# A change to a kernel

A Trainium2 kernel in raw Bass. Each change is traced through the code before it is run; then its result is given, and at the end why.

## The inputs

From the reference program:

~~~python
kernel_name = 'mk_decoder_postln_d1_seqx_r8_a6f1b9'
~~~

The reference program's inputs, by name, type and shape:

~~~text
x: float32 [4, 256, 512]
ctx_4096: float32 [4, 64, 512]
mask_1x1xSxS2_ff0: float32 [1, 1, 256, 64]
L0_attn_qkv_w: float32 [512, 1536]
L0_attn_qkv_b: float32 [1536]
L0_attn_out_w: float32 [512, 512]
L0_attn_out_b: float32 [512]
L0_xattn_q_proj_w: float32 [4096, 512]
L0_xattn_k_proj_w: float32 [1024, 512]
L0_xattn_v_proj_w: float32 [1024, 512]
L0_xattn_o_proj_w: float32 [512, 4096]
L0_xattn_q_norm_w: float32 [128]
L0_xattn_k_norm_w: float32 [128]
L0_ffn_gate_w: float32 [8, 512]
L0_ffn_base_w: float32 [512, 512]
L0_ffn_base_b: float32 [512]
L0_ffn_lora_A: float32 [8, 16, 512]
L0_ffn_lora_B: float32 [8, 512, 16]
~~~

## The kernel

This version passes the check below. Parts that the changes do not touch are left out, as marked.

~~~python
from contextlib import ExitStack
import concourse.bass as bass
from concourse import mybir
ALU = mybir.AluOpType
ACT = mybir.ActivationFunctionType
AX = mybir.AxisListType
F32 = mybir.dt.float32
F32R = mybir.dt.float32r
BF16 = mybir.dt.bfloat16
P = 128
B, SEQ, E = 4, 256, 512
NT = B * SEQ // P
KC = E // P
H, D = 32, 16
HQ = H // 4
NI = B * HQ
# ... lines 17 to 22 stand in the diff
KB = 1024
PASSES = ((0, 0), (0, 1), (1, 0))
assert MASK_A * MASK_B == 4 * MASK_VAL
def decoder_layer(nc, xT, x, ctxT, mask, wqkv, qkvb, wout, outb, wqT, wkT, wvT, woT, qn, kn,
                  gateT, baseT, baseb, loraAT, loraB, rope, ident, causal, order, out):
    with ExitStack() as ctx:
        base_at = 16512
        def at(name, kb, shape, dt):
            return nc.alloc_sbuf_tensor_at(name, shape, dt, offset=base_at + int(kb * KB))
        def sem(name):
            return ctx.enter_context(nc.semaphore(name))
        ps = ctx.enter_context(nc.psum_tensor("ps", [P, 8, 512], F32))
        KTx = at("KTx", 0, [P, XG, B * XS], F32)
        VTx = at("VTx", 8, [P, XG, B * XS], F32)
# ... lines 37 to 84 stand in the diff
        wxs = at("wxs", 88, [P, XR, 2, E], F32R)
        vwa = at("vwa", 104, [P, 2, 2, 2, E], F32R)
        vwb = at("vwb", 191, [P, 2, 2, 2, E], F32R)
# ... lines 88 to 104 left out
        fo = at("fo", 160, [P, 2, E], F32)
        fout = at("fout", 164, [P, 2, E], F32)
# ... lines 107 to 113 stand in the diff
        d_x = [sem(f"d_x{n}") for n in range(2)]
        d_xres = [sem(f"d_xres{n}") for n in range(2)]
        d_wq = [sem(f"d_wq{n}") for n in range(XR)]
        d_wx = [sem(f"d_wx{n}") for n in range(XR)]
        consts_ready, dve_consts = sem("consts_ready"), sem("dve_consts")
        ctx_hi, ctx_lo, kv_hi, kv_lo = map(sem, ("ctx_hi", "ctx_lo", "kv_hi", "kv_lo"))
        k_mm, k_sq, k_ms, k_r, k_nat, k_tr, k_done = map(
            sem, ("k_mm", "k_sq", "k_ms", "k_r", "k_nat", "k_tr", "k_done"))
# ... lines 122 to 132 stand in the diff
            sem, ("o_stat", "o_ve", "o_rstd", "x1_done", "x1_tr", "x1_hi", "x1_free", "y_init"))
        wq_hi, wq_lo, wx_hi, wx_lo = map(sem, ("wq_hi", "wq_lo", "wx_hi", "wx_lo"))
        q_mm, q_free, n_mm, n_row, n_tr, sx_mm = map(sem, ("q_mm", "q_free", "n_mm", "n_row", "n_tr", "sx_mm"))
        n_sb, n_r, p_scaled, p_masked, p_max, p_sub, p_exp, p_sum, p_rec, p_norm = map(
            sem, ("n_sb", "n_r", "p_scaled", "p_masked", "p_max", "p_sub", "p_exp", "p_sum", "p_rec", "p_norm"))
        xt_mm, xt_hi, xt_lo, z_hi, z_lo = map(sem, ("xt_mm", "xt_hi", "xt_lo", "z_hi", "z_lo"))
        vw_mm, vw_hi, vw_free, y_mm, y_add = map(sem, ("vw_mm", "vw_hi", "vw_free", "y_mm", "y_add"))
        b_hi, b_lo, f_stat, f_ve, f_rstd, f_x2, f_tr, f_hi, f_lo, f_bias = map(
            sem, ("b_hi", "b_lo", "f_stat", "f_ve", "f_rstd", "f_x2", "f_tr", "f_hi", "f_lo", "f_bias"))
        g_mm, g_sb, r_step, r_exp = map(sem, ("g_mm", "g_sb", "r_step", "r_exp"))
# ... lines 143 to 155 stand in the diff
            return (t + NT // 2) % NT if isinstance(t, int) else t - NT // 2
        def y_bank(c):
# ... lines 158 to 160 left out
        def _(sp):
            sp.dma_start(ctxraw[:], ctxT).then_inc(d_ctx, 16)
            for n in range(4):
# ... lines 164 to 171 stand in the diff
                        sp.dma_start(dst, src).then_inc(d_const, 16)
            for n in range(3):
                sp.dma_start(wraw[:, n], wqkv.rearrange("(k p) n -> p k n", p=P)[:, :, n * 512:(n + 1) * 512]
                             ).then_inc(d_w[n], 16)
# ... lines 176 to 192 stand in the diff
                sp.dma_start(wxraw[:, j], woT[j]).then_inc(d_wx[j], 16)
            with sp.Fori(1, NT // 2) as u:
# ... lines 195 to 201 stand in the diff
            def wq_load(g, j):
                sp.wait_ge(wq_lo, XR * g + j - (XR - 1))
                sp.wait_ge(wq_hi, XR * g + j - (XR - 1))
                sp.dma_start(wqraw[:, j], wqT[XR * g + j]).then_inc(d_wq[j], 16)
# ... lines 206 to 229 left out
        def _(pool):
            def minus(hi, lo, raw):
                return nc.gpsimd.tensor_tensor(lo, raw, hi.bitcast(F32), ALU.subtract)
# ... lines 233 to 251 left out
            for s in range(2):
                pool.wait_ge(d_x[s], 16)
                pool.wait_ge(x_hi, s + 1)
# ... lines 255 to 300 stand in the diff
            pool.wait_ge(wo_hi, 1)
# ... lines 302 to 307 stand in the diff
                    nc.gpsimd.tensor_tensor(xres[:, s], xres[:, s], outbs[:], ALU.add).then_inc(o_res, 1)
                    pool.wait_ge(o_ve, 2 * u + s + 1)
                    nc.gpsimd.tensor_tensor(small[:, 64 + s:65 + s], small[:, 62 + s:63 + s], mhalf[:, 0:1],
# ... lines 311 to 322 left out
            def less_max(h, j):
                pool.wait_ge(p_max, h + 1)
                nc.gpsimd.tensor_tensor(prob_of(j), prob_of(j), over(small[:, 88:96], XS),
                                        ALU.subtract).then_inc(p_sub, 1)
# ... lines 327 to 377 left out
            minus(gas[:, 0], gas[:, 1], garaw[:]).then_inc(b_lo, 1)
            def layer2(t, s):
                pool.wait_ge(f_ve, t + 1)
                nc.gpsimd.tensor_tensor(small[:, 162 + s:163 + s], small[:, 160 + s:161 + s], mhalf[:, 0:1],
                                        ALU.pow).then_inc(f_rstd, 1)
                pool.wait_ge(f_x2, t + 1)
                nc.gpsimd.tensor_tensor(yacc[:, t], x2c[:, s], basebs[:], ALU.add).then_inc(f_bias, 1)
            layer2(0, 0)
            layer2(1, 1)
            pool.wait_ge(b_hi, 2)
            minus(bases[:, 0], bases[:, 1], baseraw[:]).then_inc(b_lo, 1)
            with pool.Fori(1, NT // 2) as u:
# ... lines 390 to 397 left out
        def _(act):
            def copy(dst, src):
                return nc.scalar.activation(dst, src, ACT.Copy)
            act.sem_inc(q_free, 2)
            act.sem_inc(g_sb, 2)
            for u in range(4):
                act.wait_ge(k_mm, u + 1)
                for g in range(4):
                    act.wait_ge(k_sq, 4 * u + g)
                    nc.scalar.activation(junk[:], ps[:, u, g * XD:(g + 1) * XD], ACT.Square,
                                         accum_out=small[:, 4 * u + g:4 * u + g + 1]).then_inc(k_sq, 1)
            act.wait_ge(dve_consts, 1)
            for u in range(4):
                act.wait_ge(k_tr, u + 1)
# ... lines 412 to 440 stand in the diff
            def a_parts(u, s):
                t = 2 * u + s
                act.wait_ge(a_tr, t + 1)
                copy(aT[:, s, 0], heads(ps[:, 2 + s, :], 4)).then_inc(a_hi, 1)
            def x1_parts(u, s):
                t = 2 * u + s
                act.wait_ge(x1_tr, t + 1)
# ... lines 448 to 480 stand in the diff
            with act.Fori(1, NT // 2 - 1) as u:
                act.wait_ge(a_tr, 2 * u)
                a_copies(u, 1)
# ... lines 484 to 612 left out
        def _(dve):
            tt = nc.vector.tensor_tensor
            def high(hi, raw):
                return nc.vector.tensor_copy(hi, raw)
            def stats(src, at6, at2, step, n):
                nc.vector.bn_stats(small[:, at6:at6 + 6], src).then_inc(step, 1)
                dve.wait_ge(step, n + 1)
                dve.sem_inc(dve_passed, 1)
# ... lines 621 to 630 stand in the diff
            high(ctxs[:, 0], ctxraw[:]).then_inc(ctx_hi, 1)
            def kv_high(n):
                dve.wait_ge(d_kv[n], 16)
                high(kvs[:, n % 2, 0], kvraw[:, n]).then_inc(kv_hi, 1)
# ... lines 635 to 652 left out
            def x_high(u, s):
                dve.wait_ge(d_x[s], 16 * u + 16)
                high(xs[:, s, 0], xraw[:, s]).then_inc(x_hi, 1)
# ... lines 656 to 682 left out
            value_out(2)
            value_out(3)
# ... lines 685 to 701 stand in the diff
                    half = slice((1 - a) * D // 2, (2 - a) * D // 2)
                    own = slice(a * D // 2, (a + 1) * D // 2)
                    sin = ropes[:, s, 1, own].unsqueeze(1).broadcast_to([P, 2 * H, D // 2])
                    tt(rot[:, :, own], raw[:, :, half], sin, ALU.mult).then_inc(rope_step, 1)
                dve.wait_ge(rope_step, 4 * t + 2)
                for n in range(2):
                    cos = ropes[:, s, 0, :].unsqueeze(1).broadcast_to([P, H, D])
                    tt(qraw[:, n].rearrange("p (h d) -> p h d", d=D),
# ... lines 710 to 763 stand in the diff
            dve.wait_ge(wo_lo, 1)
# ... lines 765 to 770 left out
            def x1_low(t, s):
                dve.wait_ge(x1_hi, t + 1)
                own = bass.ds(t * P, P)
                tt(x1T[:, 1, :, own], heads(ps[:, 6 + s, :], 4), x1T[:, 0, :, own].bitcast(F32),
                   ALU.subtract).then_inc(x1_free, 1)
            def layer1a(t, s):
# ... lines 777 to 781 left out
                nc.vector.tensor_scalar(small[:, 62 + s:63 + s], small[:, 141 + 2 * s:142 + 2 * s], EPS, None,
                                        ALU.add).then_inc(o_ve, 1)
            def layer1b(t, s):
                dve.wait_ge(o_rstd, t + 1)
# ... lines 786 to 793 stand in the diff
            with dve.Fori(1, NT // 2) as u:
# ... lines 795 to 828 left out
            def xt_low(g, k):
                dve.wait_ge(xt_hi, 4 * g + k + 1)
                own = slice(4 * (k % 2), 4 * (k % 2) + 4)
                tt(pT[:, 1, k // 2, own, :], heads(ps[:, 4, :], 4), pT[:, 0, k // 2, own, :].bitcast(F32),
                   ALU.subtract).then_inc(xt_lo, 1)
            def vw_low(g, n):
                dve.wait_ge(vw_hi, 8 * g + n + 1)
                pair, head = n // 4, n % 4
                for d in range(2):
                    own = slice(XS * (head % 2), XS * (head % 2 + 1))
# ... lines 839 to 941 left out
            def x2_low(t, s):
                dve.wait_ge(f_hi, t + 1)
                own = bass.ds(t * P, P)
# ... lines 945 to 1037 left out
        def _(pe):
            mm = nc.tensor.matmul
            def product(dst, left, right):
                n = [(k, a, b) for k in range(KC) for a, b in PASSES]
                for at_, (k, a, b) in enumerate(n):
                    last = mm(dst, left(a, k), right(b, k), start=at_ == 0, stop=at_ == len(n) - 1)
# ... lines 1044 to 1051 stand in the diff
            for i, (a, b) in enumerate(((0, 0), (1, 0), (0, 1))):
                if i == 1:
# ... lines 1054 to 1065 left out
            for v in range(4):
# ... lines 1067 to 1069 left out
                for g in range(2):
                    own = slice((2 * (v % 2) + g) * XD, (2 * (v % 2) + g + 1) * XD)
# ... lines 1072 to 1075 left out
            for u in range(4):
                pe.wait_ge(k_nat, u + 1)
                if u >= 2:
                    pe.wait_ge(k_done, u - 1)
                for g in range(4):
# ... lines 1081 to 1095 stand in the diff
                    last = turn(ps[:, 2 + s, k * P:(k + 1) * P], attc[:, s, k * P:(k + 1) * P])
                last.then_inc(a_tr, 1)
            def out_product(t, s):
                pe.wait_ge(a_lo, t + 1)
                product(ps[:, 4 + s, :], lambda a, k: aT[:, s, a, k, :], lambda b, k: wos[:, b, k, :]
# ... lines 1101 to 1194 stand in the diff
                turn_att(2 * u, 0)
# ... lines 1196 to 1369 left out
def tables(np):
    half = D // 2
# ... lines 1372 to 1378 left out
def kernel(x, ctx_4096, mask_1x1xSxS2_ff0, L0_attn_qkv_w, L0_attn_qkv_b, L0_attn_out_w, L0_attn_out_b,
# ... lines 1380 to 1384 left out
    def chunks(w):
# ... lines 1386 to 1414 left out
~~~

## The check

Each version is built for the chip and then run in the instruction-level simulator with its race detector on. The run must end, and the outputs must be finite and agree with the reference within bounds. A version can fail by a data race, a semaphore race, a deadlock, NaN or inf, wrong values, a read of memory that it has not written, or a refusal by the build. The simulator fills memory that was never written with NaN and refuses most reads of bytes that still belong to an earlier tile.

## Change 1, to the kernel above

~~~diff
--- before.py
+++ after.py
@@ -17,6 +17,7 @@
 XH, XG, XD, XS = 32, 8, 128, 64
 XR = XH // XG
 NE, R = 8, 16
+KS = 3 * D + 5
 EPS = 1e-5
 MASK_VAL = -66504.0
 MASK_A, MASK_B = -1632.0, 163.0
@@ -37,48 +38,46 @@
         c0 = 16
         identf = at("identf", c0, [P, P], F32)
         maskx = at("maskx", c0 + 0.5, [P, 2, XS], F32)
-        outbs = at("outbs", c0 + 1, [P, E], F32)
-        basebs = at("basebs", c0 + 3, [P, E], F32)
-        causb = at("causb", c0 + 5, [P, P], BF16)
-        diagb = at("diagb", c0 + 6, [P, P], BF16)
-        ropes = at("ropes", c0 + 6.25, [P, 2, 2, D], F32)
-        mhalf = at("mhalf", c0 + 6.5625, [P, 8], F32)
-        wqn = at("wqn", c0 + 6.625, [P, 1], F32)
-        wkn = at("wkn", c0 + 6.6875, [P, 1], F32)
-        wqk = at("wqk", c0 + 6.75, [P, 1], F32)
-        orders = at("orders", c0 + 6.8125, [P, NE], F32)
-        small = at("small", c0 + 7, [P, 256], F32)
+        causb = at("causb", c0 + 1, [P, P], BF16)
+        diagb = at("diagb", c0 + 1.25, [P, P], BF16)
+        ropes = at("ropes", c0 + 1.5, [P, 2, 2, D], F32)
+        mhalf = at("mhalf", c0 + 1.75, [P, 8], F32)
+        orders = at("orders", c0 + 1.78125, [P, NE], F32)
+        wqn = at("wqn", c0 + 1.8125, [P, 1], F32)
+        wkn = at("wkn", c0 + 1.875, [P, 1], F32)
+        wqk = at("wqk", c0 + 1.9375, [P, 1], F32)
+        small = at("small", c0 + 2, [P, 256], F32)
         junk = at("junk", 207, [P, P], F32)
         ones = at("ones", 207.5, [P, 32], F32)
-        kvraw = at("kvraw", 142, [P, 4, KC, 512], F32)
+        ctxraw = at("ctxraw", 20, [P, KC, B * XS], F32)
+        knat = at("knat", 24, [P, 4, 512], F32)
+        causf = at("causf", 32, [P, P], F32)
+        kvraw = at("kvraw", 110, [P, 4, KC, 512], F32)
+        wraw = at("wraw", 142, [P, 3, KC, 512], F32)
+        ctxs = at("ctxs", 166, [P, 2, KC, B * XS], F32R)
         kvs = at("kvs", 174, [P, 2, 2, KC, 512], F32R)
-        ctxs = at("ctxs", 110, [P, 2, KC, B * XS], F32R)
-        ctxraw = at("ctxraw", 124, [P, KC, B * XS], F32)
-        knat = at("knat", 96, [P, 4, 512], F32)
-        wraw = at("wraw", 72, [P, 3, KC, 512], F32)
-        ws = at("ws", 24, [P, 2, 3, KC, 512], F32R)
-        xraw = at("xraw", 120, [P, 2, KC, P], F32)
-        xs = at("xs", 132, [P, 2, 2, KC, P], F32R)
-        qraw = at("qraw", 96, [P, 2, 512], F32)
-        qrot = at("qrot", 100, [P, 2, 512], F32)
-        qkvbs = at("qkvbs", 104, [P, 3, 512], F32)
-        causf = at("causf", 118, [P, P], F32)
-        qk = at("qk", 142, [P, NI, 2, 2, 64], F32)
-        vx = at("vx", 174, [P, NI, 2, 4, D], F32)
-        att = at("att", 191, [P, NI, 2, 64], F32)
-        sb = at("sb", 104, [P, 2, 2, 4, SEQ], F32)
-        pts = at("pts", 120, [P, 4, 512], F32)
-        pack = at("pack", 84, [P, 2, 2, 4, 64], F32)
-        qkt = at("qkt", 128, [P, 2, 2, 2, SEQ], F32R)
-        vst = at("vst", 140, [P, 2, 2, 4, 2 * D], F32)
-        ot = at("ot", 138, [P, SEQ], F32)
+        vx = at("vx", 20, [P, NI, 2, 4, D], F32)
+        ws = at("ws", 36, [P, 2, 3, KC, 512], F32R)
+        qraw = at("qraw", 84, [P, 2, 512], F32)
+        qrot = at("qrot", 88, [P, 2, 512], F32)
+        qkvbs = at("qkvbs", 92, [P, 3, 512], F32)
+        xraw = at("xraw", 98, [P, 2, KC, P], F32)
+        xs = at("xs", 102, [P, 2, 2, KC, P], F32R)
+        stk = at("stk", 110, [P, 2, 4, 2, 4, SEQ], F32R)
+        cpt = at("cpt", 174, [P, 2, 4, 4, SEQ], F32R)
+        pt = at("pt", 36, [P, 2, 2, 2, 2, SEQ], F32)
+        vst = at("vst", 52, [P, 2, 2, 4, 2 * D], F32)
+        ot = at("ot", 54, [P, SEQ], F32)
+        att = at("att", 88, [P, NI, 2, 64], F32)
         woraw = at("woraw", 72, [P, KC, 512], F32)
-        wos = at("wos", 88, [P, 2, KC, 512], F32R)
+        wos = at("wos", 174, [P, 2, KC, 512], F32R)
         aT = at("aT", 80, [P, 2, 2, KC, P], F32R)
-        attc = at("attc", 36, [P, 2, E], F32)
-        x1c = at("x1c", 108, [P, 2, E], F32)
-        ro = at("ro", 112, [P, 2, E], F32)
-        xres = at("xres", 154, [P, 2, E], F32)
+        attc = at("attc", 190, [P, 2, E], F32)
+        x1c = at("x1c", 104, [P, 2, E], F32)
+        ro = at("ro", 203, [P, 2, E], F32)
+        xres = at("xres", 194, [P, 2, E], F32)
+        outbs = at("outbs", 199, [P, E], F32)
+        basebs = at("basebs", 201, [P, E], F32)
         yacc = at("yacc", 24, [P, NT, E], F32)
         x1T = at("x1T", 40, [P, 2, KC, B * SEQ], F32R)
         wqs = at("wqs", 72, [P, XR, 2, KC, P], F32R)
@@ -107,7 +106,9 @@
         gl = at("gl", 168, [P, NT, NE + P], F32)
         route = at("route", 173, [P, 8, NT, NE], F32)
         wts = at("wts", 175, [P, 8, NT], F32)
-        d_const, d_ctx, d_wo, d_f = map(sem, ("d_const", "d_ctx", "d_wo", "d_f"))
+        d_const, d_ctx, d_wo, d_f, d_crow, d_bias = map(
+            sem, ("d_const", "d_ctx", "d_wo", "d_f", "d_crow", "d_bias"))
+        d_stk = [sem(f"d_stk{b}") for b in range(B)]
         d_out = [sem(f"d_out{n}") for n in range(2)]
         d_kv = [sem(f"d_kv{n}") for n in range(4)]
         d_w = [sem(f"d_w{n}") for n in range(3)]
@@ -122,11 +123,11 @@
         v_mm, v_done = sem("v_mm"), sem("v_done")
         w_hi, w_lo, x_hi, x_lo = map(sem, ("w_hi", "w_lo", "x_hi", "x_lo"))
         qkv_mm, qkv_free, rope_step, rope_done = map(sem, ("qkv_mm", "qkv_free", "rope_step", "rope_done"))
-        pack_hi, packed, tr_q, tr_k, qt_ready, kt_ready = map(
-            sem, ("pack_hi", "packed", "tr_q", "tr_k", "qt_ready", "kt_ready"))
-        s_mm, s_max, s_free, s_exp = map(sem, ("s_mm", "s_max", "s_free", "s_exp"))
-        v_ready, pt_mm, pt_sb, pts_free, ot_sb, ob_mm, o_rec, o_norm = map(
-            sem, ("v_ready", "pt_mm", "pt_sb", "pts_free", "ot_sb", "ob_mm", "o_rec", "o_norm"))
+        crow_done, qk_tr, qk_hi, qk_lo = map(sem, ("crow_done", "qk_tr", "qk_hi", "qk_lo"))
+        s_mm, s_max, m_tr, m_sb, m_zero, t_mm, s_exp = map(
+            sem, ("s_mm", "s_max", "m_tr", "m_sb", "m_zero", "t_mm", "s_exp"))
+        v_ready, pv, ot_sb, ob_mm, o_rec, o_norm = map(
+            sem, ("v_ready", "pv", "ot_sb", "ob_mm", "o_rec", "o_norm"))
         wo_hi, wo_lo, a_copy, a_tr, a_hi, a_lo, o_mm, o_res, o_sum = map(
             sem, ("wo_hi", "wo_lo", "a_copy", "a_tr", "a_hi", "a_lo", "o_mm", "o_res", "o_sum"))
         o_stat, o_ve, o_rstd, x1_done, x1_tr, x1_hi, x1_free, y_init = map(
@@ -143,13 +144,24 @@
         l_low, l_tr, l_sb, l_mm, h_sum, h_stat, h_ve, h_rstd, h_out = map(
             sem, ("l_low", "l_tr", "l_sb", "l_mm", "h_sum", "h_stat", "h_ve", "h_rstd", "h_out"))
         dve_passed, pool_passed = sem("dve_passed"), sem("pool_passed")
-        NCONST = 10
+        NCONST = 8
+        NSTK = 48 * 16
         def over(ap, n):
             return ap.unsqueeze(len(ap.shape)).broadcast_to([*ap.shape, n])
         def heads(ap, n):
             return ap.rearrange("p (a b) -> p a b", a=n)
-        def pt_bank(j):
-            return (6, 0)[j % 2]
+        def place(i):
+            return 1 - i // HQ % 2, i % HQ // 2, 2 * (i % 2)
+        def stack(i, par, a, hp):
+            slot, chunk, first = place(i)
+            return stk[64 * par:64 * par + KS, slot, chunk, a, first + hp, :]
+        def shift_rows(i, par):
+            slot, chunk, first = place(i)
+            return stk[64 * par + 2 * D:64 * par + 2 * D + 4, slot, chunk, 0, first:first + 2, :]
+        def compact(t, piece):
+            return cpt[:, t // 2 % 2, piece, :, (t % 2) * P:(t % 2 + 1) * P]
+        def top_of(i, c):
+            return small[:, 112 + 8 * (i % 2) + 4 * c:116 + 8 * (i % 2) + 4 * c]
         def vws(b):
             return (vwa, vwb)[b // 2][:, b % 2]
         def f_bank(t):
@@ -164,8 +176,6 @@
                 sp.dma_start(kvraw[:, n], (wkT, wvT)[n // 2][n % 2]).then_inc(d_kv[n], 16)
                 if n == 3:
                     for dst, src in ((identf[:], ident), (maskx[:], mask.rearrange("(c p) k -> p c k", p=P)),
-                                     (outbs[:], outb.partition_broadcast(P)),
-                                     (basebs[:], baseb.partition_broadcast(P)),
                                      (qkvbs[:].rearrange("p a b -> p (a b)"), qkvb.partition_broadcast(P)),
                                      (ropes[:], rope), (wqn[:], qn), (wkn[:], kn),
                                      (orders[:], order.partition_broadcast(P)), (causf[:], causal)):
@@ -176,17 +186,57 @@
                 if n == 0:
                     for s in range(2):
                         sp.dma_start(xraw[:, s], xT[s]).then_inc(d_x[s], 16)
-            with sp.Fori(1, NT // 2) as u:
-                for s in range(2):
-                    sp.wait_ge(x_lo, 2 * u + s - 1)
-                    sp.wait_ge(x_hi, 2 * u + s - 1)
-                    sp.dma_start(xraw[:, s], xT[2 * u + s]).then_inc(d_x[s], 16)
+            def x_load(t):
+                sp.wait_ge(x_lo, t - 1)
+                sp.wait_ge(x_hi, t - 1)
+                sp.dma_start(xraw[:, t % 2], xT[t]).then_inc(d_x[t % 2], 16)
+            def stack_rows(b, par, hp):
+                rows = slice(D * (2 * hp + par), D * (2 * hp + par + 1))
+                for a, piece, row in ((0, 0, 0), (0, 0, D), (0, 1, 2 * D + 5), (1, 0, 0), (1, 1, D), (1, 0, 2 * D + 5)):
+                    sp.dma_start(stk[64 * par + row:64 * par + row + D, 1 - b % 2, :, a, hp, :].bitcast(F32),
+                                 cpt[rows, b % 2, 2 * a + piece, :, :].bitcast(F32)).then_inc(d_stk[b], 16)
+            def const_rows(slot):
+                for par in range(2):
+                    own = slice(64 * par + 2 * D, 64 * par + 2 * D + 5)
+                    chunks = slice(1 - slot, 4)
+                    n = chunks.stop - chunks.start
+                    sp.dma_start(stk[own, slot, chunks].bitcast(F32).rearrange("p c a h k -> p c (a h k)"),
+                                 stk[own, 0, 0].bitcast(F32).rearrange("p a h k -> p (a h k)").unsqueeze(1)
+                                 .broadcast_to([5, n, 8 * SEQ])).then_inc(d_crow, 16)
+            x_load(2)
+            x_load(3)
+            sp.wait_ge(crow_done, 14)
+            const_rows(0)
+            sp.wait_ge(w_hi, 3)
             sp.wait_ge(w_lo, 3)
-            sp.wait_ge(w_hi, 3)
+            sp.wait_ge(v_mm, 4)
+            const_rows(1)
+            x_load(4)
+            x_load(5)
+            x_load(6)
+            for b in range(2):
+                sp.wait_ge(qk_hi, 4 * b + 4)
+                sp.wait_ge(qk_lo, 4 * b + 4)
+                for hp in range(4):
+                    for par in range(2):
+                        stack_rows(b, par, hp)
+                    if b == 0 and hp == 1:
+                        x_load(7)
+            sp.wait_ge(qkv_mm, 3 * NT)
             sp.dma_start(woraw[:], wout.rearrange("(k p) n -> p k n", p=P)).then_inc(d_wo, 16)
-            sp.wait_ge(packed, 2 * NI)
+            for b in range(2, B):
+                sp.wait_ge(qk_hi, 4 * b + 4)
+                sp.wait_ge(qk_lo, 4 * b + 4)
+                sp.wait_ge(t_mm, 4 * HQ * (b - 1))
+                for hp in range(4):
+                    for par in range(2):
+                        stack_rows(b, par, hp)
+            sp.wait_ge(d_stk[3], NSTK)
+            sp.dma_start(outbs[:], outb.partition_broadcast(P)).then_inc(d_bias, 16)
+            sp.dma_start(basebs[:], baseb.partition_broadcast(P)).then_inc(d_bias, 16)
             for s in range(2):
                 sp.dma_start(xres[:, s], x[s]).then_inc(d_xres[s], 16)
+            sp.wait_ge(t_mm, 4 * HQ * 3)
             for j in range(XR):
                 sp.dma_start(wqraw[:, j], wqT[j]).then_inc(d_wq[j], 16)
             for j in range(XR):
@@ -195,7 +245,7 @@
                 for s in range(2):
                     sp.wait_ge(o_sum, 2 * u + s - 1)
                     sp.dma_start(xres[:, s], x[2 * u + s]).then_inc(d_xres[s], 16)
-            sp.wait_ge(a_copy, NT)
+            sp.wait_ge(o_mm, NT)
             sp.dma_start(garaw[:, :, 0:NE], gateT).then_inc(d_f, 16)
             sp.dma_start(garaw[:, :, NE:], loraAT).then_inc(d_f, 16)
             sp.dma_start(lbs[:], loraB).then_inc(d_f, 16)
@@ -255,46 +305,58 @@
                 minus(xs[:, s, 0], xs[:, s, 1], xraw[:, s]).then_inc(x_lo, 1)
             pool.wait_ge(w_lo, 2)
             w_low(2)
-            with pool.Fori(1, NT // 2) as u:
-                for s in range(2):
-                    pool.wait_ge(d_x[s], 16 * u + 16)
-                    pool.wait_ge(x_hi, 2 * u + s + 1)
-                    minus(xs[:, s, 0], xs[:, s, 1], xraw[:, s]).then_inc(x_lo, 1)
-            nc.gpsimd.memset(pack[:], 0.0).then_inc(consts_ready, 1)
-            pool.wait_ge(consts_ready, 3)
-            nc.gpsimd.memset(pack[:, 0, 0, :, 3 * D], MASK_A).then_inc(consts_ready, 1)
-            nc.gpsimd.memset(pack[:, 1, 1, :, 3 * D], MASK_B).then_inc(pack_hi, 1)
+            pool.wait_ge(d_const, 16 * NCONST)
+            pool.wait_ge(kv_hi, 4)
+            pool.wait_ge(kv_lo, 4)
+            pool.wait_ge(w_lo, 3)
+            pool.wait_ge(x_lo, 2)
+            for par in range(2):
+                own = slice(64 * par + 2 * D, 64 * par + 2 * D + 5)
+                def column(n, count):
+                    at_ = 64 * par + 2 * D + n
+                    return identf[own, at_:at_ + 1].unsqueeze(1).broadcast_to([5, count, P])
+                rows = stk[own, 0, 0]
+                edge = small[own, 200:201]
+                nc.gpsimd.tensor_scalar(edge, identf[own, 64 * par + 2 * D + 4:64 * par + 2 * D + 5], MASK_B, None,
+                                        ALU.mult).then_inc(crow_done, 1)
+                pool.wait_ge(crow_done, 7 * par + 1)
+                nc.gpsimd.tensor_scalar(rows[:, 0, :, 0:P], column(4, 4), MASK_A, None, ALU.mult
+                                        ).then_inc(crow_done, 1)
+                pool.wait_ge(crow_done, 7 * par + 2)
+                nc.gpsimd.memset(rows[:, 0, :, P:].bitcast(F32), 0.0).then_inc(crow_done, 1)
+                for r in range(2):
+                    pool.wait_ge(crow_done, 7 * par + 3 + 2 * r)
+                    nc.gpsimd.tensor_scalar(rows[:, 1, r::2, 0:P], column(2 * par + r, 2), -1.0, None, ALU.mult
+                                            ).then_inc(crow_done, 1)
+                    pool.wait_ge(crow_done, 7 * par + 4 + 2 * r)
+                    nc.gpsimd.tensor_tensor(rows[:, 1, r::2, P:], edge.unsqueeze(1).broadcast_to([5, 2, P]),
+                                            column(2 * par + r, 2), ALU.subtract).then_inc(crow_done, 1)
+                pool.wait_ge(crow_done, 7 * par + 7)
+            for t in range(2, NT):
+                pool.wait_ge(d_x[t % 2], 16 * (t // 2) + 16)
+                pool.wait_ge(x_hi, t + 1)
+                minus(xs[:, t % 2, 0], xs[:, t % 2, 1], xraw[:, t % 2]).then_inc(x_lo, 1)
+            pool.wait_ge(qkv_mm, 3 * NT)
             nc.gpsimd.memset(vst[:], 1.0).then_inc(v_ready, 1)
-            pool.wait_ge(consts_ready, 4)
-            pool.wait_ge(pack_hi, 1)
             pool.wait_ge(v_ready, 1)
-            def pack_qk(i):
-                pool.wait_ge(tr_k, i + 1)
-                for a in range(2):
-                    nat = qk[:, i, :, a, :].rearrange("p c (j d) -> p c j d", j=4)
-                    hi = pack[:, a, :, :, 0:D]
-                    hi2 = pack[:, a, :, :, (1 + a) * D:(2 + a) * D]
-                    lo = pack[:, a, :, :, (2 - a) * D:(3 - a) * D]
-                    nc.gpsimd.tensor_copy(hi.bitcast(F32R), nat).then_inc(pack_hi, 1)
-                    nc.gpsimd.tensor_copy(hi2.bitcast(F32R), nat).then_inc(pack_hi, 1)
-                    pool.wait_ge(pack_hi, 4 * i + 2 * a + 3)
-                    pool.sem_inc(pool_passed, 1)
-                    nc.gpsimd.tensor_tensor(lo, nat, hi, ALU.subtract).then_inc(packed, 1)
-            def v_copy(i, par):
-                nc.gpsimd.tensor_copy(vst[:, par, :, :, 0:D], vx[:, i]).then_inc(v_ready, 1)
-            pool.wait_ge(rope_done, 2 * 2 + 1)
-            pack_qk(0)
-            v_copy(0, 0)
-            pack_qk(1)
-            pool.wait_ge(rope_done, 2 * NT + 1)
-            with pool.Fori(1, NI // 2) as u:
+            pool.wait_ge(qkv_free, 3 * NT + 6)
+            def v_copy(i):
+                if 3 <= i < NI // 2 + 3:
+                    pool.wait_ge(m_zero, 2 * (i - 2))
+                if i >= 2:
+                    pool.wait_ge(pv, i - 1)
+                nc.gpsimd.tensor_copy(vst[:, i % 2, :, :, 0:D], vx[:, i]).then_inc(v_ready, 1)
+            def clear_shift(i):
+                pool.wait_ge(t_mm, 4 * i + 4)
+                pool.wait_ge(v_ready, i + 4)
                 for par in range(2):
-                    i = 2 * u + par
-                    pack_qk(i)
-                    pool.wait_ge(pts_free, 4 * i - 4)
-                    v_copy(i - 1, 1 - par)
-            pool.wait_ge(pts_free, 4 * NI - 4)
-            v_copy(NI - 1, 1)
+                    if par:
+                        pool.wait_ge(m_zero, 2 * i + 1)
+                    nc.gpsimd.memset(shift_rows(i, par).bitcast(F32), 0.0).then_inc(m_zero, 1)
+            for i in range(NI):
+                v_copy(i)
+                if 2 <= i < NI // 2 + 2:
+                    clear_shift(i - 2)
             def wq_low(h, j):
                 pool.wait_ge(wq_hi, h + 1)
                 minus(wqs[:, j, 0], wqs[:, j, 1], wqraw[:, j]).then_inc(wq_lo, 1)
@@ -302,6 +364,7 @@
             minus(wos[:, 0], wos[:, 1], woraw[:]).then_inc(wo_lo, 1)
             wq_low(0, 0)
             wq_low(1, 1)
+            pool.wait_ge(d_bias, 32)
             with pool.Fori(0, NT // 2) as u:
                 for s in range(2):
                     pool.wait_ge(d_xres[s], 16 * u + 16)
@@ -412,29 +475,27 @@
                 n, t = u // 2, u % 2
                 nc.scalar.activation(KTx[:, 4 * n:4 * n + 4, t * P:(t + 1) * P], heads(ps[:, 4 + u % 2, :], 4),
                                      ACT.Copy, scale=wqk[:, 0:1]).then_inc(k_done, 1)
-            def q_out(i, par):
-                act.wait_ge(tr_q, i + 1)
-                copy(qkt[:, par, 0].rearrange("p a b -> p (a b)"), ps[:, 0, :]).then_inc(qt_ready, 1)
-            def k_out(i, par):
-                act.wait_ge(tr_k, i + 2)
-                copy(qkt[:, par, 1].rearrange("p a b -> p (a b)"), ps[:, 1, :]).then_inc(kt_ready, 1)
-            def exps(i, par, c):
-                act.wait_ge(s_free, 2 * i + c + 3)
-                nc.scalar.activation(sb[:, par, c], sb[:, par, c], ACT.Exp, scale=0.25).then_inc(s_exp, 1)
-            def pt_out(i, exp_next, k_next):
-                for f in range(4):
-                    act.wait_ge(pt_mm, 4 * i + f + 1)
-                    act.wait_ge(pts_free, 4 * i + f + 1)
-                    copy(pts[:, f], ps[:, pt_bank(f), :]).then_inc(pt_sb, 1)
-                    if f == 1 and k_next:
-                        k_out(i + 2, 1 - exp_next)
-                    if f == 1 and exp_next is not None:
-                        exps(i + 1, exp_next, 0)
-            def ot_out(i, first=False):
-                act.wait_ge(pts_free, 4 * i + 8)
-                if not first:
-                    act.wait_ge(ob_mm, i)
-                copy(ot[:], ps[:, 7, 0:SEQ]).then_inc(ot_sb, 1)
+            def qk_high(t):
+                if t >= 4:
+                    act.wait_ge(d_stk[t // 2 - 2], NSTK)
+                for a in range(2):
+                    act.wait_ge(qk_tr, 2 * t + a + 1)
+                    copy(compact(t, 2 * a), heads(ps[:, 6 + a, :], 4)).then_inc(qk_hi, 1)
+            def x_high(t):
+                act.wait_ge(d_x[t % 2], 16 * (t // 2) + 16)
+                act.wait_ge(qkv_mm, 3 * t - 3)
+                copy(xs[:, t % 2, 0], xraw[:, t % 2]).then_inc(x_hi, 1)
+            def shift_out(i):
+                act.wait_ge(m_tr, i + 1)
+                for par in range(2):
+                    copy(shift_rows(i, par), ps[0:4, 6, 0:SEQ].unsqueeze(1).broadcast_to([4, 2, SEQ])
+                         ).then_inc(m_sb, 1)
+            def exps(i, u):
+                act.wait_ge(t_mm, 4 * i + u + 1)
+                if u == 0 and i >= 2:
+                    act.wait_ge(pv, i - 1)
+                nc.scalar.activation(pt[:, i % 2, u // 2, u % 2, :, :], heads(ps[:, 4 + u % 2, :], 2), ACT.Exp,
+                                     scale=0.25).then_inc(s_exp, 1)
             def a_copies(u, s):
                 act.wait_ge(o_norm, HQ * (u + 1))
                 copy(heads(attc[:, s], HQ), att[:, bass.ds(u * HQ, HQ), s, :]).then_inc(a_copy, 1)
@@ -448,33 +509,23 @@
                 copy(x1T[:, 0, :, bass.ds(t * P, P)], heads(ps[:, 6 + s, :], 4)).then_inc(x1_hi, 1)
                 copy(yacc[:, t], x1c[:, s]).then_inc(y_init, 1)
             act.sem_inc(y_init, 2)
-            q_out(0, 0)
-            k_out(0, 0)
-            q_out(1, 1)
-            k_out(1, 1)
-            exps(0, 0, 0)
-            exps(0, 0, 1)
-            q_out(2, 0)
-            pt_out(0, 1, True)
-            exps(1, 1, 1)
-            ot_out(0, True)
-            with act.Fori(1, NI // 2 - 1) as u:
-                for par in range(2):
-                    i = 2 * u + par
-                    q_out(i + 1, 1 - par)
-                    pt_out(i - 1, par, True)
-                    exps(i, par, 1)
-                    ot_out(i - 1)
-            for i in (NI - 2, NI - 1):
-                if i < NI - 1:
-                    q_out(i + 1, 1)
-                pt_out(i - 1, i % 2, i < NI - 1)
-                exps(i, i % 2, 1)
-                ot_out(i - 1)
-                a_copies(0, i % 2)
-            pt_out(NI - 1, None, False)
+            for t in range(NT):
+                if t >= 1:
+                    qk_high(t - 1)
+                if t + 2 < NT:
+                    x_high(t + 2)
+            qk_high(NT - 1)
+            for k in range(1, NI + 2):
+                if k <= NI:
+                    shift_out(k - 1)
+                if k >= 2:
+                    for u in range(4):
+                        exps(k - 2, u)
+                if k >= NI:
+                    if k == NI:
+                        act.wait_ge(d_stk[3], NSTK)
+                    a_copies(0, k - NI)
             a_parts(0, 0)
-            ot_out(NI - 1)
             act.wait_ge(a_tr, 1)
             a_copies(1, 0)
             a_parts(0, 1)
@@ -621,10 +672,8 @@
                 nc.vector.bn_aggr(small[:, at2:at2 + 2], small[:, at6:at6 + 6]).then_inc(step, 1)
                 dve.wait_ge(step, n + 2)
             dve.sem_inc(qkv_free, 6)
-            dve.sem_inc(s_free, 2)
             dve.sem_inc(vw_free, 2)
-            for started in (rope_done, xt_lo):
-                dve.sem_inc(started, 1)
+            dve.sem_inc(xt_lo, 1)
             dve.sem_inc(y_add, 2)
             dve.sem_inc(h_out, 2)
             dve.wait_ge(d_ctx, 16)
@@ -685,17 +734,16 @@
             nc.vector.tensor_copy(causb[:], causf[:]).then_inc(dve_consts, 1)
             nc.vector.tensor_scalar(diagb[:], identf[:], MASK_A, None, ALU.mult).then_inc(dve_consts, 1)
             dve.wait_ge(kv_lo, 4)
-            def project(u, s, more):
-                t = 2 * u + s
-                dve.wait_ge(rope_done, 2 * t + 1)
+            def project(t):
+                u, s = t // 2, t % 2
+                if t > 0:
+                    dve.wait_ge(rope_done, 2 * t)
                 for n in range(2):
                     dve.wait_ge(qkv_mm, 3 * t + n + 1)
                     tt(qraw[:, n], ps[:, 3 * s + n, :], qkvbs[:, n], ALU.add).then_inc(qkv_free, 1)
-                dve.wait_ge(qkv_mm, 3 * t + 3)
-                tt(vx[:, bass.ds(u * HQ, HQ), s, :, 0:D],
-                   ps[:, 3 * s + 2, :].rearrange("p (a j d) -> p a j d", a=HQ, j=4),
-                   qkvbs[:, 2].rearrange("p (a j d) -> p a j d", a=HQ, j=4), ALU.add).then_inc(qkv_free, 1)
                 dve.wait_ge(qkv_free, 3 * t + 8)
+                if t > 0:
+                    dve.wait_ge(qk_tr, 2 * t)
                 raw = qraw[:].rearrange("p n (h d) -> p (n h) d", d=D)
                 rot = qrot[:].rearrange("p n (h d) -> p (n h) d", d=D)
                 for a in range(2):
@@ -710,54 +758,54 @@
                        qraw[:, n].rearrange("p (h d) -> p h d", d=D), cos, ALU.mult).then_inc(rope_step, 1)
                 dve.wait_ge(rope_step, 4 * t + 4)
                 for n in range(2):
-                    tt(qk[:, bass.ds(u * HQ, HQ), s, n, :], heads(qraw[:, n], HQ), heads(qrot[:, n], HQ),
-                       ALU.add).then_inc(rope_done, 1)
-                if more:
-                    x_high(u + 1, s)
-            with dve.Fori(0, NT // 2 - 1) as u:
-                for s in range(2):
-                    dve.wait_ge(x_lo, 2 * u + s + 1)
-                    project(u, s, True)
-            for s in range(2):
-                project(NT // 2 - 1, s, False)
-            def top_of(c):
-                return heads(small[:, 112 + 4 * c:116 + 4 * c], 2)
-            def scores_of(c):
-                return ps[:, 2 + 2 * c:4 + 2 * c, :].rearrange("p r (j k) -> p r j k", j=2)
+                    tt(qrot[:, n], qraw[:, n], qrot[:, n], ALU.add).then_inc(rope_done, 1)
+                dve.wait_ge(qkv_mm, 3 * t + 3)
+                tt(vx[:, u * HQ:(u + 1) * HQ, s, :, 0:D],
+                   ps[:, 3 * s + 2, :].rearrange("p (a j d) -> p a j d", a=HQ, j=4),
+                   qkvbs[:, 2].rearrange("p (a j d) -> p a j d", a=HQ, j=4), ALU.add).then_inc(qkv_free, 1)
+            def qk_low(t):
+                for a in range(2):
+                    dve.wait_ge(qk_hi, 2 * t + a + 1)
+                    tt(compact(t, 2 * a + 1), heads(ps[:, 6 + a, :], 4), compact(t, 2 * a).bitcast(F32), ALU.subtract
+                       ).then_inc(qk_lo, 1)
+            for t in range(NT):
+                project(t)
+                if t >= 1:
+                    qk_low(t - 1)
             def score_max(i, c):
                 dve.wait_ge(s_mm, 2 * i + c + 1)
-                nc.vector.tensor_reduce(top_of(c), scores_of(c), AX.X, ALU.max).then_inc(s_max, 1)
-            def less_max(i, par, c):
-                dve.wait_ge(s_max, 2 * i + c + 1)
-                tt(sb[:, par, c].rearrange("p (j r) k -> p r j k", r=2), scores_of(c), over(top_of(c), SEQ),
-                   ALU.subtract).then_inc(s_free, 1)
+                if c == 0 and i >= 2:
+                    dve.wait_ge(m_tr, i - 1)
+                nc.vector.tensor_reduce(heads(top_of(i, c), 2),
+                                        ps[:, 2 * c:2 * c + 2, :].rearrange("p r (j k) -> p r j k", j=2), AX.X, ALU.max
+                                        ).then_inc(s_max, 1)
+            def ot_out(i):
+                dve.wait_ge(pv, i + 1)
+                if i >= 1:
+                    dve.wait_ge(ob_mm, i)
+                nc.vector.tensor_copy(ot[:], ps[:, 7, 0:SEQ]).then_inc(ot_sb, 1)
             out_of = ps[:, 7, SEQ:].rearrange("p (h d) -> p h d", d=2 * D)
-            def sum_over(i):
+            def norm_out(i):
                 dve.wait_ge(ob_mm, i + 1)
-                nc.vector.reciprocal(small[:, 120:128], out_of[:, :, D]).then_inc(o_rec, 1)
-            def norm_out(i):
+                nc.vector.reciprocal(small[:, 192:200], out_of[:, :, D]).then_inc(o_rec, 1)
                 dve.wait_ge(o_rec, i + 1)
-                tt(att[:, i].rearrange("p c (j d) -> p (c j) d", d=D), out_of[:, :, 0:D], over(small[:, 120:128], D),
+                tt(att[:, i].rearrange("p c (j d) -> p (c j) d", d=D), out_of[:, :, 0:D], over(small[:, 192:200], D),
                    ALU.mult).then_inc(o_norm, 1)
-            def quad(i, par, norm=True):
-                score_max(i, 0)
-                less_max(i, par, 0)
-                if norm:
-                    sum_over(i - 2)
-                    norm_out(i - 2)
-                score_max(i, 1)
-                less_max(i, par, 1)
-            quad(0, 0, False)
-            quad(1, 1, False)
-            with dve.Fori(1, NI // 2 - 1) as u:
-                for par in range(2):
-                    quad(2 * u + par, par)
-            dve.wait_ge(d_wo, 16)
-            high(wos[:, 0], woraw[:]).then_inc(wo_hi, 1)
-            quad(NI - 2, 0)
-            quad(NI - 1, 1)
-            sum_over(NI - 2)
-            norm_out(NI - 2)
+            for k in range(NI + 1):
+                if k < NI:
+                    score_max(k, 0)
+                if k >= 3:
+                    ot_out(k - 3)
+                if k < NI:
+                    score_max(k, 1)
+                if k == 0:
+                    qk_low(NT - 1)
+                if k >= 3:
+                    norm_out(k - 3)
+                if k == 3 * HQ:
+                    dve.wait_ge(d_wo, 16)
+                    dve.wait_ge(d_stk[2], NSTK)
+                    high(wos[:, 0], woraw[:]).then_inc(wo_hi, 1)
             def wq_high(g, j):
                 dve.wait_ge(d_wq[j], 16 * g + 16)
                 high(wqs[:, j, 0], wqraw[:, j]).then_inc(wq_hi, 1)
@@ -786,8 +834,10 @@
                 dve.wait_ge(y_init, t + 1)
                 nc.vector.tensor_scalar(x1c[:, s], ro[:, s], small[:, 140 + 2 * s:141 + 2 * s],
                                         small[:, 64 + s:65 + s], ALU.subtract, ALU.mult).then_inc(x1_done, 1)
+            ot_out(NI - 2)
+            norm_out(NI - 2)
+            ot_out(NI - 1)
             a_low(0, 0)
-            sum_over(NI - 1)
             norm_out(NI - 1)
             a_low(1, 1)
             layer1a(0, 0)
@@ -1044,8 +1094,6 @@
                 return last
             def turn(dst, src):
                 return nc.tensor.transpose(dst, src, identf[:])
-            pe.sem_inc(pts_free, 4)
-            pe.sem_inc(tr_k, 1)
             pe.sem_inc(vw_mm, 1)
             pe.wait_ge(ctx_hi, 1)
             pe.wait_ge(kv_hi, 1)
@@ -1081,15 +1129,25 @@
                     last = turn(ps[:, 4 + u % 2, g * P:(g + 1) * P], knat[:, u, g * XD:(g + 1) * XD])
                 last.then_inc(k_tr, 1)
             pe.wait_ge(k_done, 4)
-            with pe.Fori(0, NT // 2) as u:
-                for s in range(2):
-                    t = 2 * u + s
-                    pe.wait_ge(x_lo, t + 1)
-                    for n in range(3):
+            def turn_qk(t):
+                pe.wait_ge(rope_done, 2 * t + 2)
+                if t > 0:
+                    pe.wait_ge(qk_lo, 2 * t)
+                for a in range(2):
+                    for c in range(4):
+                        last = turn(ps[:, 6 + a, c * P:(c + 1) * P], qrot[:, a, c * P:(c + 1) * P])
+                    last.then_inc(qk_tr, 1)
+            for t in range(NT):
+                s = t % 2
+                pe.wait_ge(x_lo, t + 1)
+                for n in range(3):
+                    if t == 0:
                         pe.wait_ge(w_lo, n + 1)
-                        pe.wait_ge(qkv_free, 3 * t + n + 1)
-                        product(ps[:, 3 * s + n, :], lambda a, k: xs[:, s, a, k, :],
-                                lambda b, k: ws[:, b, n, k, :]).then_inc(qkv_mm, 1)
+                    pe.wait_ge(qkv_free, 3 * t + n + 1)
+                    product(ps[:, 3 * s + n, :], lambda a, k: xs[:, s, a, k, :],
+                            lambda b, k: ws[:, b, n, k, :]).then_inc(qkv_mm, 1)
+                    if n == 1 and t >= 1:
+                        turn_qk(t - 1)
             def turn_att(t, s):
                 pe.wait_ge(a_copy, t + 1)
                 for k in range(KC):
@@ -1101,94 +1159,98 @@
                         ).then_inc(o_mm, 1)
             def turn_x1(t, s):
                 pe.wait_ge(x1_done, t + 1)
+                pe.wait_ge(o_norm, NI)
                 pe.wait_ge(x1_free, t + 1)
                 for k in range(KC):
                     last = turn(ps[:, 6 + s, k * P:(k + 1) * P], x1c[:, s, k * P:(k + 1) * P])
                 last.then_inc(x1_tr, 1)
-            def turn_qk(i):
-                pe.wait_ge(packed, 2 * i + 2)
-                for a, done in ((0, tr_q), (1, tr_k)):
-                    for p in range(2):
-                        for c in range(2):
-                            last = turn(ps[:, a, (2 * p + c) * P:(2 * p + c + 1) * P],
-                                        pack[:, a, c, 2 * p:2 * p + 2, :].rearrange("p j d -> p (j d)"))
-                    last.then_inc(done, 1)
-            def scores(i, par, c):
-                pe.wait_ge(qt_ready, i + 1)
-                pe.wait_ge(kt_ready, i + 1)
-                pe.wait_ge(s_free, 2 * i + c + 1)
-                for j in range(4):
-                    own = slice(64 * (j % 2), 64 * (j % 2) + 3 * D + 1)
-                    mm(ps[:, 2 + 2 * c + j % 2, (j // 2) * SEQ:(j // 2 + 1) * SEQ],
-                       qkt[own, par, 0, j // 2, c * P:(c + 1) * P], qkt[own, par, 1, j // 2, :], start=j < 2, stop=False)
-                for r in range(2):
-                    last = mm(heads(ps[:, 2 + 2 * c + r, :], 2)[:, :, c * P:(c + 1) * P], diagb[:],
+            def natural(i, c):
+                if c == 0 and i % HQ == 0:
+                    pe.wait_ge(d_stk[i // HQ], NSTK)
+                if c == 0 and i >= NI // 2:
+                    pe.wait_ge(m_zero, 2 * (i - NI // 2) + 2)
+                if i == 0:
+                    pe.wait_ge(qkv_free, 3 * NT + (2, 4)[c])
+                else:
+                    pe.wait_ge(s_max, 2 * i + c - 1)
+                for hp in range(2):
+                    for par in range(2):
+                        mm(ps[:, 2 * c + par, hp * SEQ:(hp + 1) * SEQ], stack(i, par, 0, hp)[:, c * P:(c + 1) * P],
+                           stack(i, par, 1, hp), start=hp == 0, stop=False)
+                for par in range(2):
+                    last = mm(heads(ps[:, 2 * c + par, :], 2)[:, :, c * P:(c + 1) * P], diagb[:],
                               causb[:].unsqueeze(1).broadcast_to([P, 2, P]), start=False, stop=True)
                 last.then_inc(s_mm, 1)
-            def turn_probs_pair(i, par, half, last_two=False):
-                for j in (2 * half, 2 * half + 1):
-                    if j == 0:
-                        pe.wait_ge(s_exp, 2 * i + 2)
-                    elif j == 1:
-                        pe.wait_ge(qt_ready, NI if last_two else i + 3)
-                    else:
-                        pe.wait_ge(pt_sb, 4 * i + j - 1)
-                    for kc in range(2):
-                        for c in range(2):
-                            last = turn(ps[:, pt_bank(j), (2 * kc + c) * P:(2 * kc + c + 1) * P],
-                                        sb[:, par, c, j, kc * P:(kc + 1) * P])
-                    last.then_inc(pt_mm, 1)
-            def values(i, par, first=False):
+            def turn_max(i):
+                pe.wait_ge(s_max, 2 * i + 2)
+                if i == 0:
+                    pe.wait_ge(qk_lo, 2 * NT)
+                else:
+                    pe.wait_ge(m_sb, 2 * i)
+                for c in range(2):
+                    last = turn(ps[0:4, 6, c * P:(c + 1) * P], top_of(i, c))
+                last.then_inc(m_tr, 1)
+            def turned(i, u):
+                kc, par = u // 2, u % 2
+                if u == 0:
+                    pe.wait_ge(m_sb, 2 * i + 2)
+                if 4 * i + u < 2:
+                    pe.wait_ge(qkv_free, 3 * NT + 6)
+                else:
+                    pe.wait_ge(s_exp, 4 * i + u - 1)
+                bank = ps[:, 4 + par, :]
+                for hp in range(2):
+                    mm(bank[:, hp * SEQ:(hp + 1) * SEQ], stack(i, par, 1, hp)[:, kc * P:(kc + 1) * P],
+                       stack(i, par, 0, hp), start=hp == 0, stop=False)
+                mm(heads(bank, 2)[:, :, kc * P:(kc + 1) * P], causb[:], diagb[:].unsqueeze(1).broadcast_to([P, 2, P]),
+                   start=False, stop=True).then_inc(t_mm, 1)
+            def values(i):
+                pe.wait_ge(s_exp, 4 * i + 4)
                 pe.wait_ge(v_ready, i + 2)
-                if not first:
+                if i == 0:
+                    pe.wait_ge(qk_lo, 2 * NT)
+                else:
                     pe.wait_ge(o_norm, i)
-                for j in range(4):
-                    pe.wait_ge(pt_sb, 4 * i + j + 1)
-                    for kc in range(2):
-                        last = mm(ps[32 * j:32 * j + 2 * D, 7, 0:SEQ], vst[:, par, kc, j, :],
-                                  pts[:, j, kc * SEQ:(kc + 1) * SEQ], start=kc == 0, stop=kc == 1)
-                    last.then_inc(pts_free, 1)
+                for kc in range(2):
+                    for j in range(4):
+                        last = mm(ps[32 * j:32 * j + 2 * D, 7, 0:SEQ], vst[:, i % 2, kc, j, :],
+                                  pt[:, i % 2, kc, j % 2, j // 2, :], start=kc == 0, stop=kc == 1)
+                last.then_inc(pv, 1)
             def turn_out(i):
                 pe.wait_ge(ot_sb, i + 1)
                 for c in range(2):
                     last = turn(ps[:, 7, SEQ + c * P:SEQ + (c + 1) * P], ot[:, c * P:(c + 1) * P])
                 last.then_inc(ob_mm, 1)
-            pe.wait_ge(qkv_free, 3 * NT + 3)
-            turn_qk(0)
-            pe.wait_ge(qkv_free, 3 * NT + 6)
-            scores(0, 0, 0)
-            scores(0, 0, 1)
-            turn_qk(1)
-            scores(1, 1, 0)
-            def quad(i, par, out=True, more=True):
-                if more:
-                    turn_qk(i + 1)
-                turn_probs_pair(i - 1, 1 - par, 0, not more)
-                if out:
-                    turn_out(i - 2)
-                scores(i, par, 1)
-                turn_probs_pair(i - 1, 1 - par, 1)
-                if more:
-                    scores(i + 1, 1 - par, 0)
-                values(i - 1, 1 - par, not out)
-            quad(1, 1, out=False)
-            with pe.Fori(1, NI // 2 - 1) as u:
-                for par in range(2):
-                    quad(2 * u + par, par)
-            quad(NI - 2, 0)
-            quad(NI - 1, 1, more=False)
-            turn_out(NI - 2)
-            turn_att(0, 0)
-            turn_att(1, 1)
-            for half in range(2):
-                turn_probs_pair(NI - 1, 1, half, True)
-            values(NI - 1, 1)
+            pe.wait_ge(d_crow, 4 * 16)
+            for k in range(NI + 2):
+                if k < NI:
+                    natural(k, 0)
+                if 1 <= k <= NI:
+                    turn_max(k - 1)
+                if k >= 2:
+                    turned(k - 2, 0)
+                    turned(k - 2, 1)
+                if k >= 3:
+                    values(k - 3)
+                if k < NI:
+                    natural(k, 1)
+                if k == 0:
+                    turn_qk(NT - 1)
+                if k >= 2:
+                    turned(k - 2, 2)
+                    turned(k - 2, 3)
+                if k >= 3:
+                    turn_out(k - 3)
+                if k >= NI:
+                    turn_att(k - NI, k - NI)
+            values(NI - 1)
             def queries(g, j, nh):
                 pe.wait_ge(wq_lo, XR * g + j + 1)
                 pe.wait_ge(q_free, 8 * g + 2 * j + nh + 1)
                 product(ps[:, nh, :], lambda a, k: wqs[:, j, a, k, :],
                         lambda b, k: x1T[:, b, k, nh * 512:(nh + 1) * 512]).then_inc(q_mm, 1)
             pe.wait_ge(wo_lo, 1)
+            pe.wait_ge(s_exp, 4 * NI)
             out_product(0, 0)
             turn_out(NI - 1)
             with pe.Fori(1, NT // 2) as u:
~~~

### Trace

1. Hunks in order.
 - Constants: `KS = 53`.
 - SBUF map: new `stk`, `cpt`, `pt`. `outbs` moves from `c0 + 1` to 199 and `basebs` from `c0 + 3` to 201. `small`, `vx`, `ws`, `xs`, `att`, `wos`, `attc`, `ro` and `xres` also move.
 - Semaphores: `d_crow`, `d_bias`, `d_stk[b]` and the qk, max and shift semaphores; `NCONST` 10 to 8.
 - Helpers `place`, `stack`, `shift_rows`, `compact`, `top_of`.
 - SP: unrolled `x_load`, `const_rows`, `stack_rows`, late bias loads, `t_mm` waits, and `o_mm` in place of `a_copy` before `garaw`.
 - Pool: constant rows, `v_copy`, `clear_shift`, a `d_bias` wait.
 - ACT: `qk_high`, `x_high`, `shift_out`, `exps`.
 - DVE: unrolled `project`, `qk_low`, `score_max`, `ot_out`, `norm_out`.
 - PE: `turn_qk`, `natural`, `turn_max`, `turned`, `values`; banks 0-7.

2. Early memory map, in KiB. `stk` is 64: slot 0 at 110-142 (over `kvraw`), slot 1 at 142-174 (over `wraw` and `ctxs`). `cpt` is 32: 174-206 (over `kvs`). Pool writes slot 0 after `pool.wait_ge(kv_hi, 4)` and `kv_lo, 4`. `const_rows(1)` follows `w_hi`, `w_lo` 3 and `v_mm` 4. `vx` 20-36 lies over `ctxraw`, `knat` and `causf`, all used up before the projection. `pt` 36-52, `vst` 52-54 and `ot` 54-55 sit over `ws`, and the `vst` memset waits `qkv_mm` 24. Closed.

3. Constant rows. Each `par` increments `crow_done` 7 times: edge 1, MASK_A 1, memset 1, two for each of two r. SP waits 14, which agrees. Operands start at partitions 32 and 96. Row 4 gives MASK_A × MASK_B only for queries in the first half and keys in the second. Rows 0-3 give −1 at `2*par + r`, matching the order of `top_of` through `heads(...,2)` (r = par, j = hp). `d_crow`: four DMAs, 64. Arithmetic is right.

4. Projection counts. `qkv_free` starts at 6, and tile t brings it to 3t+8 after q and k, then 3t+9 after v. PE waits 3t+n+1 for bank 3s+n, which is the release by tile t−2. At the hand-over, banks 0 and 1 are free at 26 and banks 2 and 3 at 28, matching `(2, 4)[c]`. Banks 4 and 5 are free at 30, matching `3 * NT + 6`. `project(t)` waits `qk_tr` 2t before rewriting `qrot`; `turn_qk(t-1)` needs `rope_done` 2t and `qk_lo` 2(t−1), both already produced. No cycle.

5. Could ACT's first `x_hi` increment stand in for DVE's second? `x_high(2)` waits `qkv_mm` 3, which needs `w_lo` 3. Pool runs `w_low(2)` only after `pool.wait_ge(x_hi, s + 1)` with s=1. DVE's two come first. Closed.

6. SP order against ACT. At t=5 ACT waits `d_stk[0]` 768 = 48 × 16, and `stack_rows` issues 4·2·6 = 48 DMAs. The embedded `x_load(7)` needs `x_hi` 6, which ACT reaches at t=3. The second round, b=2, waits `t_mm` 32, reached by `turned(7)` at k=9, before `natural(16)`. No deadlock.

7. Attention pipeline, middle trip k=10.
 - `turn_max(9)` waits `s_max` 20, from `score_max(9,1)`. `turned(8)` waits `m_sb` 18, and ACT's `shift_out(8)` ran at k=9.
 - `values(7)` needs `s_exp` 32 and `o_norm` 7, both from the preceding trips. DVE takes `ot_out(7)` between its two maxima, and PE issues `values(7)` before `natural(10,1)`, so neither side is stranded.
 - Shift rows: `natural(16)` waits `m_zero` 2, from `clear_shift(0)`. That waits `v_ready` 4 = memset plus three copies. For i in 3..18, `m_zero` ≥ 2(i−2) is the count already made by earlier clears. Closed.

8. Tail of attention. At k=32 `turn_att(0)` overwrites bank 2 after `turn_max(31)` has waited `s_max` 64. At k=33 `turn_out(30)` waits DVE's `ot_out(30)`, which follows `dve.wait_ge(wo_lo, 1)`. Pool reaches the `wos` subtraction after `v_copy(31)`, which needs `pv` 30, from `values(29)` at k=32. Closed. `x1T` at 40-72 overlies `pt`, `vst` and `ot`; the new `pe.wait_ge(o_norm, NI)` in `turn_x1` holds it back.

9. `cpt` area reuse. `wos` 174-190 is first written after `d_stk[2]` is full, which frees `cpt` slot 0. `attc` 190-194 waits `d_stk[3]`, as do the `outbs` and `basebs` loads and `xres`. The addresses of `wqraw` and `wxraw` are in lines left out, so their `t_mm` 96 guard cannot be judged.

10. How long must the moved biases live? `outbs` is 199-201 and `basebs` 201-203. The unchanged line `vwb = at("vwb", 191, [P, 2, 2, 2, E], F32R)` spans 2·2·2·512·4 = 16384 bytes, so 191-207. `vwb[:, 1]` is 199-207, and its part indexed [0, 1] is exactly 201-203.
 `outbs` is read only in the first layer norm's residual add; in the printed flow that precedes cross-attention's use of `vwb`.
 `basebs` is different: `layer2` does `nc.gpsimd.tensor_tensor(yacc[:, t], x2c[:, s], basebs[:], ALU.add)` after `f_x2`, at the second layer norm.

11. Is that half of `vwb` really written in between? `vws(b)` returns `(vwa, vwb)[b // 2][:, b % 2]`. `vw_low` takes `pair, head = n // 4, n % 4` with n up to 7, and `d in range(2)`, with partition halves `XS * (head % 2)`. The store lines themselves are left out, but pair 1 with d=1 fits batch 3, `vwb[:, 1]`; heads 0-3 would fill both partition halves and both E rows. Those are the value-times-output weights for batch 3, needed for every head group before `yacc` is finished. They therefore replace `basebs` before `layer2` runs.

12. Is `basebs` loaded again? The only load is the moved `sp.dma_start(basebs[:], baseb.partition_broadcast(P)).then_inc(d_bias, 16)`, which `wait_ge(d_bias, 32)` matches with `outbs`. The older code loaded it once among the constants, at KiB 19, which no later buffer used. The unprinted lines are unchanged, and nothing there had reason to reload it.

13. What kind of failure? The overwrite follows the early load, and the late read follows cross-attention through `yacc`, the second norm and `f_x2`, so ordering holds and no race is needed. The bytes are written and finite, hence no NaN. `yacc` then receives x2 plus batch-3 products instead of the base bias, different on every partition.

14. Weighing: synchronisation and counts close in the printed lines. The one fault, on every schedule, is `basebs` placed within `vwb` while still needed at the end. Forecast: the run ends with finite but wrong outputs.

Verdict before the run: it gives wrong values (chance of passing: 7 in 100).

### Result

The version read memory that it had not written, or went out of bounds.

~~~text
RuntimeError: Attempt to read data for sbuf tensor basebs_92 (id: 49) accessed memory that's potentially conflicting with
  - vwb_98 (line 32, 
~~~

## Trying a fix

Step 10 found this: `basebs_92` is the bias at 201-203 KiB and `vwb_98` the tensor at 191-207. The refusal makes it an ownership failure, not wrong values. The message is cut after line 32. The repair needs bytes that stay free through `layer2`.

~~~diff
--- before.py
+++ after.py
@@ -78,5 +78,5 @@
         xres = at("xres", 194, [P, 2, E], F32)
         outbs = at("outbs", 199, [P, E], F32)
-        basebs = at("basebs", 201, [P, E], F32)
+        basebs = at("basebs", c0 + 3, [P, E], F32)
         yacc = at("yacc", 24, [P, NT, E], F32)
         x1T = at("x1T", 40, [P, 2, KC, B * SEQ], F32R)
@@ -234,5 +234,4 @@
             sp.wait_ge(d_stk[3], NSTK)
             sp.dma_start(outbs[:], outb.partition_broadcast(P)).then_inc(d_bias, 16)
-            sp.dma_start(basebs[:], baseb.partition_broadcast(P)).then_inc(d_bias, 16)
             for s in range(2):
                 sp.dma_start(xres[:, s], x[s]).then_inc(d_xres[s], 16)
@@ -242,4 +241,6 @@
             for j in range(XR):
                 sp.dma_start(wxraw[:, j], woT[j]).then_inc(d_wx[j], 16)
+            sp.wait_ge(v_ready, NI + 1)
+            sp.dma_start(basebs[:], baseb.partition_broadcast(P)).then_inc(d_bias, 16)
             with sp.Fori(1, NT // 2) as u:
                 for s in range(2):
~~~

At 19-21 KiB `basebs` lies between `small` and `yacc`, its place before the change. Only `vx`, from 20, overlaps late; `v_ready` 33, one memset and 32 copies, proves it finished. Pool reaches `d_bias` 32 after those copies, and the `wqraw` and `wxraw` loads are already issued, so no cycle appears. `outbs` likely dies before `vwb` is written. A later fault hidden by the early stop is the remaining risk. Chance of passing: 85 in 100.

The patched version passed the check.

The pass confirms that `basebs` at 19-21 KiB survives to `layer2`; the patched version was not run on a chip. It cures the fault but orders more than needed: the late overlap, 20-21, holds `vx[:, 0]` and `vx[:, 1]`, finished before `t_mm` 64 through `m_zero` 2. The load place of change 1, after `sp.wait_ge(d_stk[3], NSTK)`, should therefore do, unrun; the still older place among the constants would not, because `vx` is written over 20-21 afterwards. The patch gives up the address and the load place that change 1 gave `basebs`; the attention rewrite stays.

## Why change 1 failed

The deciding rule comes from the check: most reads of bytes that still belong to another tensor are refused, the late read of `basebs` among them. Before the change `c0 + 3` kept the bias out of every later buffer's bytes, so one early load was enough.

A chip would be harmed as well: two live tensors share physical bytes, so weights would be added in place of the bias (not run; the `vwb` stores are left out).

The trace in hindsight. Steps 10 to 12 reached the right pair, and their arithmetic holds. The error is in steps 13 and 14. Step 13 lets `yacc` receive "x2 plus batch-3 products instead of the base bias", and step 14 forecasts that "the run ends with finite but wrong outputs". Both follow the values as a chip would and assume that the simulator lets the read through.

By the rule above the run stops at the late read, before any output is compared. Step 14 should have ranked that refusal ahead of the comparison.

`outbs`, also under `vwb`, stays at 199 in the patched version. Its only printed read is in the first norm, as step 10 said, and the pass agrees.

To carry over. When a buffer is moved by hand-chosen offset, compare its last read with every later tensor covering those bytes; if the overlap is live and the accesses are ordered, forecast this simulator's refusal of the read, which it makes for most such reads, before any wrong value.
